# Rotary cross-attention followed by a capacity-limited top-two mixture of experts

A Trainium2 kernel in raw Bass, and a series of changes to it. Each change is traced through the code, then its result is given.

Sixteen batches of 256 tokens run through a software pipeline whose steps start at -4 and end at 17. TensorE, VectorE (DVE), ScalarE (ACT), GpSimd and the SP DMA queue work on several batches of it in one step. Many per-batch buffers come in pairs chosen by step parity, and explicit semaphore counts order every hand-over. GpSimd scatters each token's row, with its gate and a tag column, into per-expert queues in HBM, while SP stores the unrouted base sum to `out`. A second loop over eight experts loads each queue, runs the two-layer network in chunks of 512, 512 and 260 rows with operands split into high and low halves, and GpSimd adds the weighted rows to `out` by token number. Rows without a token are directed to rows of `out` from `ALL` on.

## The inputs

The reference program's inputs, by name, type and shape:

~~~text
x: float32 [16, 256, 128]
ctx_1024: float32 [16, 1601, 128]
L0_xattn_q_w: float32 [128, 128]
L0_xattn_q_b: float32 [128]
L0_xattn_k_w: float32 [128, 128]
L0_xattn_k_b: float32 [128]
L0_xattn_v_w: float32 [128, 128]
L0_xattn_v_b: float32 [128]
L0_xattn_o_w: float32 [128, 128]
L0_xattn_o_b: float32 [128]
L0_ffn_router_w: float32 [8, 128]
L0_ffn_w1: float32 [8, 128, 512]
L0_ffn_w2: float32 [8, 512, 128]
~~~

## The kernel

This version passes the check below. Parts that the changes do not touch are left out, as marked.

~~~python
from contextlib import ExitStack
import numpy as np
import concourse.bass as bass
from concourse import mybir
F32 = mybir.dt.float32
F32R = mybir.dt.float32r
BF16 = mybir.dt.bfloat16
I32 = mybir.dt.int32
U32 = mybir.dt.uint32
ALU = mybir.AluOpType
ACT = mybir.ActivationFunctionType
AX = mybir.AxisListType.X
P = 128
BATCHES = 16
TOKENS = 256
CONTEXT = 1601
DIM = 128
HEADS = 16
HD = DIM // HEADS
BLOCK = 64
TILES = TOKENS // P
GROUPS = HEADS // 4
UNITS = GROUPS * TILES
EXPERTS = 8
HIDDEN = 512
ALL = BATCHES * TOKENS
CAPACITY = int(1.25 * ALL * 2 / EXPERTS) + 1
QUEUE = 1344
INIT_P = 64
INIT_R = QUEUE // INIT_P
USED = 1284
ROW = DIM + 2
EPS = 1e-5
MASKED = -1e30
FAR = float(1 << 20)
PARTS = 3
PAIRS = 6
FLAG_ROW = PAIRS * HD
MAX_ROWS = FLAG_ROW + 1
CONST_ROWS = P - FLAG_ROW
MASK_ROW = 64
KEY_TILE = [0, 0, 1, 2]
BIAS_ROWS = 96
TAIL = USED - CAPACITY + 1
LEFT = EXPERTS * TAIL
CHUNKS = [512, 512, USED - 1024]
FC = HIDDEN // P
IDENT, COSQ, SINQ, COSK, SINK = 0, P, P + TOKENS, P + 2 * TOKENS, P + 3 * TOKENS
EXPERT = P + 4 * TOKENS
LIMIT = EXPERT + 8
START = LIMIT + 8
TOK = START + 8
CONSTS = TOK + 2
WQ, WQR, WK, WKR, WV, WO, WR = (n * DIM for n in range(7))
WEIGHTS = WR + EXPERTS
def build(nc, x, ctx_in, weights, col_bias, row_bias, consts, consts16, q_rows, k_rows, w1, w2, out):
    scr_q = nc.dram_tensor("q_scratch", [2, MASK_ROW, HEADS * TOKENS], BF16).ap()
    scr_k = nc.dram_tensor("k_scratch", [2, FLAG_ROW, HEADS * TOKENS], BF16).ap()
    queues = nc.dram_tensor("queues", [EXPERTS * QUEUE + 4 * TOKENS, ROW], F32).ap()
    NCH = len(CHUNKS)
    def tiles_of(c):
        return [(4 * c + t, t * P, min(P, CHUNKS[c] - t * P)) for t in range(-(-CHUNKS[c] // P))]
    def full_tiles(c):
        return [t for t in tiles_of(c) if t[2] == P]
    es = ExitStack()
    with es:
        def sb(name, shape, dt=F32):
            return es.enter_context(nc.sbuf_tensor(name, shape, dt))
        def two(name, shape, dt=F32):
            return [sb(f"{name}{n}", shape, dt) for n in range(2)]
        def sem(name):
            return es.enter_context(nc.semaphore(name))
        bank = [es.enter_context(nc.psum_tensor(f"bank{n}", [P, 512], F32)) for n in range(8)]
# ... lines 74 to 125 left out
        place = sb("place", [P, TILES, EXPERTS])
        over = sb("over", [P, TILES, EXPERTS])
        place2 = sb("place2", [P, TILES, EXPERTS])
        picked = sb("picked", [P, 2, TILES, EXPERTS])
        index = two("index", [P, 2 * TILES], I32)
        mask_rows = sb("mask_rows", [P, 3, TOKENS], BF16)
        empty = sb("empty", [INIT_P, INIT_R, ROW])
        xs = two("xs", [P, 11, ROW])
        row_gate = two("row_gate", [P, 11])
        row_token = two("row_token", [P, 11], I32)
        tokf = two("tokf", [P, 11])
        same = sb("same", [P, 2, 2 * P])
        twice = sb("twice", [P, 2])
# ... lines 139 to 152 left out
        with ExitStack() as packs:
            def pack_buffers(name, shape):
                return [packs.enter_context(nc.sbuf_tensor(f"{name}{n}", shape, BF16)) for n in range(2)]
# ... lines 156 to 160 left out
        left_same = sb("left_same", [LEFT, LEFT])
        left_yT = sb("left_yT", [P, LEFT])
        left_ys = sb("left_ys", [LEFT, 2, DIM])
        hid = two("hid", [P, FC, 512])
        hidp = two("hidp", [P, 2, FC, 512], F32R)
        S = {}
        for name in """consts_in masks_in pack_rows_in masks_made vbias_mm obias_s x_in c_in bias_s bias_made init_made spare_made init_out dump_out v_ones counted half_set
            stats1_s mv1_s var1_s rstd1_s xn1_s xt_mm xct_s q_mm k_mm roped_q roped_k qk_s part1 rest_s part2 part3
            scr_w packed0 packed1 packed2 packed3 a_mm max_s mparts mt_mm mt_s m_packed0 m_packed1 v_mm v_s b_mm prob_s pv_mm csb_s
            ct_mm rec_s norm_s ctxt_mm ctxt_s y_mm xr_in x1_s stats2_s mv2_s var2_s rstd2_s xn2_s
            tags_set rowcopy_s base_s tok_s base_out0 base_out1 xn2t_mm xn2t_s logit_mm top_s exp_gate gate_s both_s prefix_mm ranked
            router indexed xs_cleared past_dve past_pool past_sp scattered0 scattered1
            xs_first xs_rest xs_in vacant_s tags_s left_in left_set left_kept left_mm left_weighed left_ready left_added w_in w_hi w_lo xt2_mm xt_hi xt_lo up_mm silu_s h_hi h_lo down_mm yt_s yt_mm ys_s said_mm found paired meet_mm met added0 added1 added2""".split():
            S[name] = sem(name)
        block = es.enter_context(nc.Block())
        def after(eng, name, per, batch, n=None):
            n = per if n is None else n
            if isinstance(batch, int):
                if batch >= BATCHES:
                    batch, n = BATCHES - 1, per
                if batch * per + n <= 0:
                    return
            eng.wait_ge(S[name], batch * per + n)
        def after_same(eng, name, per, par, pair, ahead):
            n = pair + (par + ahead) // 2
            if not isinstance(n, int) or n >= 0:
                eng.wait_ge(S[f"{name}{(par + ahead) % 2}"], n * per + per)
        CONST_LOADS = 5 * 16
        PACK_ROWS = 6 * 16
        ROUTER = 8
        def apart(eng, name):
            eng.sem_inc(S[name], 1)
        def on(batch):
            return not isinstance(batch, int) or 0 <= batch < BATCHES
        FIRST, LOOP, END, LAST = -4, 2, 10, 18
        def steps(eng, body):
            for k in range(FIRST, LOOP):
                body(k, k % 2, k // 2)
            with eng.Fori(0, (END - LOOP) // 2) as n:
                body(n * 2 + LOOP, 0, n + LOOP // 2)
                body(n * 2 + (LOOP + 1), 1, n + LOOP // 2)
            for k in range(END, LAST):
                body(k, k % 2, k // 2)
        def experts(eng, body):
            for e in range(EXPERTS):
                body(e, e % 2)
        def chunk_done(eng, name, per, e, c, n=None):
            n = per if n is None else n
            v = (e * NCH + c) * per + n
            if isinstance(e, int) and v <= 0:
                return
            eng.wait_ge(S[name], v)
        def meets(e):
            return 2 <= e < EXPERTS
        def added_all(eng, e):
            for c in range(NCH):
                eng.wait_ge(S[f"added{c}"], e * (16 * len(full_tiles(c))))
        @block.sync
        def _(sp):
            def load_x(j, par):
# ... lines 221 to 225 left out
                apart(sp, "past_sp")
                sp.dma_start(xin[par][:], x[j, :, :].rearrange("(t p) c -> p t c", p=P)).then_inc(S["x_in"], 16)
            def load_context(j, par):
                if not on(j):
                    return
                after(sp, "xt_mm", 1, j - 1)
                apart(sp, "past_sp")
                sp.dma_start(cin[par][:], ctx_in[j, 0:TOKENS, :].rearrange("(t p) c -> p t c", p=P)).then_inc(S["c_in"], 16)
            load_x(0, 0)
            load_context(0, 0)
            sp.dma_start(cst[:], consts).then_inc(S["consts_in"], 16)
            sp.dma_start(wts[:], weights).then_inc(S["consts_in"], 16)
            sp.dma_start(cbias[:], col_bias).then_inc(S["consts_in"], 16)
            sp.dma_start(rbias[:], row_bias.unsqueeze(0).to_broadcast([P, DIM])).then_inc(S["consts_in"], 16)
            sp.dma_start(cst16[:], consts16).then_inc(S["consts_in"], 16)
            sp.dma_start(mask_rows[MASK_ROW:P, 0, :], q_rows[MASK_ROW - FLAG_ROW:, :]).then_inc(S["masks_in"], 16)
            sp.dma_start(mask_rows[MASK_ROW:P, 1:3, :], k_rows[MASK_ROW - FLAG_ROW:, :, :]).then_inc(S["masks_in"], 16)
            load_x(1, 1)
            for n in range(2):
                sp.dma_start(scr_q[n, FLAG_ROW:MASK_ROW, :].rearrange("r (h t) -> r h t", h=HEADS),
                             q_rows[0:MASK_ROW - FLAG_ROW, :].unsqueeze(1).to_broadcast(
                                 [MASK_ROW - FLAG_ROW, HEADS, TOKENS])).then_inc(S["pack_rows_in"], 16)
                for v in range(2):
                    sp.dma_start(k_pack[n][FLAG_ROW:MASK_ROW, v, :, :],
                                 k_rows[0:MASK_ROW - FLAG_ROW, v, :].unsqueeze(1).to_broadcast(
                                     [MASK_ROW - FLAG_ROW, HEADS, TOKENS])).then_inc(S["pack_rows_in"], 16)
            def empty_queues(first, last):
                for e in range(first, last):
                    sp.dma_start(queues[e * QUEUE:(e + 1) * QUEUE, :].rearrange("(p r) c -> p r c", p=INIT_P),
                                 empty[:]).then_inc(S["init_out"], 16)
            load_context(1, 1)
            sp.wait_ge(S["init_made"], 1)
            sp.dma_start(out[ALL:ALL + QUEUE, :].rearrange("(p r) c -> p r c", p=INIT_P),
                         empty[:, :, 0:DIM]).then_inc(S["dump_out"], 16)
            empty_queues(0, 2)
            REST_OF_QUEUES = [(2, 4), (4, 6), (6, 7), (7, 8)]
            def parts_out(j, par, s):
                if not on(j):
                    return
                to = (scr_q, scr_k)[s][par, 0:FLAG_ROW, :].rearrange("(n d) (h t) -> (d h) n t", n=PAIRS, h=HEADS)
                if s == 0:
                    for quarter in range(4):
                        after(sp, f"packed{quarter}", 32, j - 2)
                        apart(sp, "past_sp")
                    after(sp, "part3", 1, j)
                    apart(sp, "past_sp")
                    for part, at, times in ((0, 0, 3), (1, 3, 2), (2, 5, 1)):
                        sp.dma_start(to[:, at:at + times, :],
                                     parts[:, part, 0, :].unsqueeze(1).to_broadcast([P, times, TOKENS])
                                     ).then_inc(S["scr_w"], 16)
                else:
                    for at, run in ((0, 3), (3, 2), (5, 1)):
                        sp.dma_start(to[:, at:at + run, :], parts[:, 0:run, 1, :]).then_inc(S["scr_w"], 16)
            def pack(j, par, quarter):
                if not on(j):
                    return
                if quarter == 0:
                    after(sp, "scr_w", 96, j)
                    apart(sp, "past_sp")
                after(sp, "b_mm", UNITS, j - 2, 2 * quarter + 2)
                apart(sp, "past_sp")
                hs = slice(4 * quarter, 4 * quarter + 4)
                cs = slice(4 * quarter * TOKENS, (4 * quarter + 4) * TOKENS)
                sp.dma_start(q_pack[par][0:MASK_ROW, hs, :].rearrange("p h t -> p (h t)"), scr_q[par, :, cs]
                             ).then_inc(S[f"packed{quarter}"], 16)
                sp.dma_start(k_pack[par][0:FLAG_ROW, :, hs, :].rearrange("p v h t -> p v (h t)"),
                             scr_k[par, :, cs].unsqueeze(1).to_broadcast([FLAG_ROW, 2, 4 * TOKENS])
                             ).then_inc(S[f"packed{quarter}"], 16)
# ... lines 294 to 300 left out
            def body(k, par, pair):
                other = 1 - par
                if isinstance(k, int) and k == -2:
                    sp.wait_ge(S["pack_rows_in"], PACK_ROWS)
                pack(k + 1, other, 3)
                parts_out(k + 2, par, 0)
# ... lines 307 to 315 left out
                if on(k - 2):
                    after(sp, "base_s", 1, k - 2)
                    sp.dma_start(out[bass.ds((k - 2) * TOKENS, TOKENS), :].rearrange("(t p) c -> p t c", p=P),
                                 base[par][:]).then_inc(S[f"base_out{par}"], 16)
                if on(k):
                    after(sp, "x1_s", 1, k - 2)
                    apart(sp, "past_sp")
                    after(sp, "xr_in", 16, k - 1)
                    apart(sp, "past_sp")
                    sp.dma_start(xres[par][:], x[k, :, :].rearrange("(t p) c -> p t c", p=P)).then_inc(S["xr_in"], 16)
                pack(k + 2, par, 2)
                if isinstance(k, int) and -2 <= k < LOOP:
                    empty_queues(*REST_OF_QUEUES[k + 2])
            steps(sp, body)
            def load_expert(e, par):
                if isinstance(e, int) and e >= EXPERTS:
                    return
                if not isinstance(e, int) or e >= 2:
                    sp.wait_ge(S["tags_s"], (e - 1) * 2)
                    apart(sp, "past_sp")
                chunk_done(sp, "xt2_mm", 1, e - 1, 0)
                apart(sp, "past_sp")
                start = e * QUEUE
                full = queues[bass.ds(start, 10 * P), :].rearrange("(p t) c -> p t c", t=10)
                if isinstance(e, int) and e == 0:
                    sp.dma_start(xs[par][:, 0:4, :], full[:, 0:4, :]).then_inc(S["xs_first"], 16)
                    sp.dma_start(xs[par][:, 4:10, :], full[:, 4:10, :]).then_inc(S["xs_rest"], 16)
                else:
                    sp.dma_start(xs[par][:, 0:10, :], full).then_inc(S["xs_in"], 16)
                sp.dma_start(xs[par][0:USED - 10 * P, 10, :],
                             queues[bass.ds(start + 10 * P, USED - 10 * P), :]
                             ).then_inc(S["xs_rest" if isinstance(e, int) and e == 0 else "xs_in"], 16)
# ... lines 348 to 360 left out
            for n in range(2):
                sp.wait_ge(S[f"scattered{n}"], BATCHES // 2 * 2 * TILES * 16)
            load_expert(0, 0)
            for e in range(EXPERTS):
                sp.dma_start(left[TAIL * e:TAIL * (e + 1), :], queues[e * QUEUE + 10 * P:e * QUEUE + USED, DIM:DIM + 2]
                             ).then_inc(S["left_in"], 16)
            def body2(e, par):
                load_weights(e + 1, 1 - par)
                load_expert(e + 1, 1 - par)
            experts(sp, body2)
            sp.wait_ge(S["init_out"], 16 * EXPERTS)
            sp.wait_ge(S["dump_out"], 16)
            for n in range(2):
                sp.wait_ge(S[f"base_out{n}"], 16 * BATCHES // 2)
            added_all(sp, EXPERTS)
            sp.wait_ge(S["left_added"], 16)
        @block.tensor
        def _(pe):
            def mm(o, l, r, start=True, stop=True):
                return nc.tensor.matmul(o, l, r, start=start, stop=stop)
# ... lines 381 to 615 left out
                last.then_inc(S["meet_mm"], 1)
            def body2(e, par):
                first = isinstance(e, int) and e == 0
                for c in range(NCH):
                    s = (e_par(par) + c) % 2
                    hidden(e, par, c, s)
                    if c == 2:
                        results_across(e, 0, s)
                    if c < NCH - 1:
                        rows_across(e, par, c + 1)
                    else:
                        rows_across(e + 1, 1 - par, 0)
                    if c >= 1:
                        out_of_hidden(e, par, c - 1, 1 - s)
                    elif not first:
                        out_of_hidden(e - 1, 1 - par, NCH - 1, 1 - s)
                    if c < 2 and not first:
                        results_across(e - 1, c + 1, s)
                    if c == 2 and meets(e):
                        meeting_rows(e)
            def e_par(par):
                return par * NCH
            pe.wait_ge(S["scattered0"], BATCHES // 2 * 2 * TILES * 16)
            for n in range(10):
                mm(up[3][:], wts[:, WO:WO + DIM], wts[:, 0:512])
# ... lines 641 to 749 left out
            def body2(e, par):
                first = isinstance(e, int) and e == 0
                for c in range(NCH):
                    s = (par * NCH + c) % 2
                    for f in range(FC):
                        if f == 2:
                            if c < NCH - 1:
                                split_rows(e, c + 1, 1 - s)
                            else:
                                split_rows(e + 1, 0, 1 - s)
                        chunk_done(act, "up_mm", FC, e, c, f + 1)
                        chunk_done(act, "h_lo", FC, e, c - 2, f + 1)
                        nc.scalar.activation(hid[s][:, f, 0:CHUNKS[c]], up[f][:, 0:CHUNKS[c]], ACT.Silu
                                             ).then_inc(S["silu_s"], 1)
                        if f == 0:
                            chunk_done(act, "down_mm", 1, e, c - 2)
                        nc.scalar.activation(hidp[s][:, 0, f, 0:CHUNKS[c]], up[f][:, 0:CHUNKS[c]], ACT.Silu
                                             ).then_inc(S["h_hi"], 1)
                    if c >= 1:
                        copy_results(e, c - 1, 1 - s)
                    elif not first:
                        copy_results(e - 1, NCH - 1, 1 - s)
                    if c == 0:
                        split_weights(e + 1, 1 - par)
# ... lines 774 to 776 left out
        def _(dve):
# ... lines 778 to 780 left out
            def maximum(j, par, u):
                if not on(j):
                    return
                hg, i2 = divmod(u, TILES)
                after(dve, "a_mm", UNITS, j, u + 1)
                if u == 0:
                    after(dve, "mparts", 4, j - 2)
                v.reduce_max(maxima[par][:, 4 * hg:4 * hg + 4, i2],
                             ab[u % 2][:].rearrange("p (h c) -> p h c", c=P), AX).then_inc(S["max_s"], 1)
            def maximum_parts(j, par, half, n):
# ... lines 791 to 797 left out
                else:
                    after(dve, "mparts", 4, j, 2 * half + 1)
                    v.scalar_tensor_tensor(max_parts[half][:, 1, :, :], src, -1.0, max_parts[half][:, 0, :, :],
                                           ALU.mult, ALU.subtract).then_inc(S["mparts"], 1)
            def norm1(k, par, n):
                j = k + 4
# ... lines 804 to 817 left out
                elif n == 2:
                    after(dve, "mv1_s", 2, j)
                    after(dve, "rstd1_s", 1, j - 1)
                    v.tensor_scalar(var1[:], mv1[:, :, 1], EPS, None, ALU.add).then_inc(S["var1_s"], 1)
                else:
                    after(dve, "rstd1_s", 1, j)
                    after(dve, "xt_mm", 1, j - 2)
                    for t in range(TILES):
                        v.tensor_scalar(xn1[par][:, t, :], xin[par][:, t, :], mv1[:, t, 0:1], rstd1[:, t:t + 1],
                                        ALU.subtract, ALU.mult).then_inc(S["xn1_s"], 1)
            def norm2(k, par, n):
                j = k - 1
                if not on(j):
                    return
                if n == 0:
                    after(dve, "x1_s", 1, j)
                    after(dve, "mv2_s", 2, j - 1)
                    for t in range(TILES):
                        v.bn_stats(stats2[:, t, :], x1[1 - par][:, t, :]).then_inc(S["stats2_s"], 1)
                elif n == 1:
                    after(dve, "stats2_s", 2, j)
# ... lines 839 to 843 left out
                else:
                    after(dve, "mv2_s", 2, j)
                    after(dve, "rstd2_s", 1, j - 1)
                    v.tensor_scalar(var2[:], mv2[:, :, 1], EPS, None, ALU.add).then_inc(S["var2_s"], 1)
            def normalise_result(k, par, pair, t):
                j = k - 2
                if not on(j):
                    return
                if t == 0:
                    after(dve, "rstd2_s", 1, j)
                    after_same(dve, "scattered", 64, par, pair, -4)
                    after_same(dve, "base_out", 16, par, pair, -4)
                v.tensor_scalar(rows[par][:, 0, t, 0:DIM], x1[par][:, t, :], mv2[:, t, 0:1], rstd2[:, t:t + 1],
                                ALU.subtract, ALU.mult).then_inc(S["xn2_s"], 1)
            def base_and_tags(k, par):
                j = k - 2
                if not on(j):
                    return
                dve.wait_ge(S["tags_set"], 6)
                v.tensor_tensor(rows[par][:, :, :, DIM + 1], rows[par][:, :, :, DIM + 1], tag_step[:], ALU.add
                                ).then_inc(S["tok_s"], 1)
                after(dve, "xn2_s", 2, j)
                v.tensor_tensor(base[par][:], x1[par][:], rows[par][:, 0, :, 0:DIM], ALU.add).then_inc(S["base_s"], 1)
            def context(k):
                j = k - 1
                if not on(j):
                    return
                sums = [m[:].rearrange("p (h c) -> p h c", c=32) for m in (m0, m1)]
                for t in range(TILES):
                    after(dve, "ct_mm", 2, j, t + 1)
                    if t == 0:
                        after(dve, "norm_s", 2, j - 1)
                    v.reciprocal(recip[t][:], sums[t][:, :, HD]).then_inc(S["rec_s"], 1)
                after(dve, "ctxt_mm", 1, j - 1)
                for t in range(TILES):
                    after(dve, "rec_s", 2, j, t + 1)
                    v.tensor_tensor(ctxn[:, t, :].rearrange("p (h c) -> p h c", c=HD), sums[t][:, :, 0:HD],
                                    recip[t][:].unsqueeze(2).to_broadcast([P, HEADS, HD]), ALU.mult
                                    ).then_inc(S["norm_s"], 1)
            def rope(k, name, mms, m, which, c0, b0, i):
# ... lines 884 to 888 left out
                v.scalar_tensor_tensor((straight, turned)[i][:, which, :], m[:, i * TOKENS:(i + 1) * TOKENS],
                                       cbias[:, b0 + i:b0 + i + 1], cst[:, c0 + i * TOKENS:c0 + (i + 1) * TOKENS],
                                       ALU.add, ALU.mult).then_inc(S[name], 1)
            def route(k, par, n):
                j = k - 2
                if not on(j):
                    return
                def done(ins):
                    ins.then_inc(S["router"], 1)
                def need(count):
                    after(dve, "router", ROUTER, j, count)
                if n == 0:
# ... lines 901 to 920 left out
                elif n == 3:
                    need(3)
                    after(dve, "prefix_mm", 1, j - 1)
                    v.tensor_tensor(both16[:], chosen[:, 0, :, :], chosen[:, 1, :, :], ALU.add).then_inc(S["both_s"], 1)
                elif n == 4:
                    after(dve, "prefix_mm", 1, j)
                    dve.wait_ge(S["counted"], 5)
                    after(dve, "ranked", 1, j - 1)
                    done(v.tensor_tensor(place[:], m0[:, 0:16].rearrange("p (t e) -> p t e", t=TILES),
                                         count[:].unsqueeze(1).to_broadcast([P, TILES, EXPERTS]), ALU.add))
                    need(4)
                    done(v.tensor_tensor(over[:], place[:], cst[:, LIMIT:LIMIT + 8].unsqueeze(1).to_broadcast(
                        [P, TILES, EXPERTS]), ALU.is_ge))
                    v.tensor_tensor(count[:], count[:], m0[:, 16:24], ALU.add).then_inc(S["ranked"], 1)
                elif n == 5:
                    need(5)
# ... lines 937 to 947 left out
            def masks(n):
                if n == 0:
                    dve.wait_ge(S["masks_in"], 32)
                for dst, src in ((q_pack[n], 0), (k_pack[n][:, 0], 1), (k_pack[n][:, 1], 2)):
                    v.tensor_copy(dst[MASK_ROW:P], mask_rows[MASK_ROW:P, src, :].unsqueeze(1).to_broadcast(
                        [P - MASK_ROW, HEADS, TOKENS])).then_inc(S["masks_made"], 1)
            def start():
                dve.wait_ge(S["vbias_mm"], 1)
                v.tensor_tensor(rbias[:], rbias[:], cb[:, 0:DIM], ALU.add).then_inc(S["obias_s"], 1)
            def bias_parts(n):
                dve.wait_ge(S["obias_s"], 1)
                if n == 0:
                    v.memset(bias_rows[:], 0.0).then_inc(S["bias_made"], 1)
                    v.tensor_copy(rbias16[:, 0, :], rbias[:]).then_inc(S["bias_s"], 1)
                    dve.wait_ge(S["bias_s"], 1)
                    v.tensor_tensor(rbias_rest[:, 0, :], rbias[:], rbias16[:, 0, :], ALU.subtract).then_inc(S["bias_s"], 1)
                    dve.wait_ge(S["bias_s"], 2)
                    v.tensor_copy(rbias16[:, 1, :], rbias_rest[:, 0, :]).then_inc(S["bias_s"], 1)
                    dve.wait_ge(S["bias_s"], 3)
                    v.tensor_tensor(rbias_rest[:, 1, :], rbias_rest[:, 0, :], rbias16[:, 1, :], ALU.subtract
                                    ).then_inc(S["bias_s"], 1)
                else:
                    dve.wait_ge(S["bias_s"], 4)
                    dve.wait_ge(S["bias_made"], 1)
                    for row, src in ((0, rbias), (32, rbias_rest[:, 0, :]), (64, rbias_rest[:, 1, :])):
                        v.tensor_copy(bias_rows[row:row + 1, :, :],
                                      src[row:row + 1, :].unsqueeze(1).to_broadcast([1, TILES, DIM])
                                      ).then_inc(S["bias_made"], 1)
            def body(k, par, pair):
                other = 1 - par
                maximum(k + 1, other, 1)
                norm1(k, par, 0)
                normalise_result(k, par, pair, 0)
                normalise_result(k, par, pair, 1)
                maximum(k + 1, other, 2)
                base_and_tags(k, par)
                norm1(k, par, 1)
                maximum(k + 1, other, 3)
                context(k)
                maximum_parts(k + 1, other, 0, 0)
                norm1(k, par, 2)
                maximum_parts(k + 1, other, 0, 1)
# ... lines 990 to 1027 left out
            def rest_of_rows(e, c, s):
                if isinstance(e, int) and e >= EXPERTS:
                    return
                chunk_done(dve, "xt_hi", 1, e, c)
                v.tensor_tensor(xTp[s][:, 1, 0:CHUNKS[c]], xt[:, 0:CHUNKS[c]], xTp[s][:, 0, 0:CHUNKS[c]].bitcast(F32),
                                ALU.subtract).then_inc(S["xt_lo"], 1)
            def rest_of_weights(e, par):
                if isinstance(e, int) and e >= EXPERTS:
                    return
                dve.wait_ge(S["w_hi"], 2 * e + 2)
                v.tensor_tensor(w1p[par][:, 1, :], w1raw[par][:], w1p[par][:, 0, :].bitcast(F32), ALU.subtract
                                ).then_inc(S["w_lo"], 1)
                v.tensor_tensor(w2p[par][:, 1, :, :], w2raw[par][:], w2p[par][:, 0, :, :].bitcast(F32), ALU.subtract
                                ).then_inc(S["w_lo"], 1)
            def tags(e, par):
                if isinstance(e, int) and e == 0:
                    dve.wait_ge(S["xs_first"], 16)
                    dve.wait_ge(S["xs_rest"], 32)
                else:
                    dve.wait_ge(S["xs_in"], e * 32)
                if not isinstance(e, int) or e > 0:
                    added_all(dve, e - 1)
                apart(dve, "past_dve")
                weight, tag = xs[par][:, :, DIM], xs[par][:, :, DIM + 1]
                def done(ins):
                    ins.then_inc(S["vacant_s"], 1)
                done(v.tensor_scalar(total[0][:], weight, 1.0, None, ALU.add))
                done(v.scalar_tensor_tensor(vacant[:], tag, 0.0, spare[:], ALU.is_equal, ALU.mult))
                done(v.scalar_tensor_tensor(number[:], tag, -1.0, tag, ALU.mult, ALU.max))
                done(v.scalar_tensor_tensor(share[:], tag, 0.0, weight, ALU.is_ge, ALU.max))
                dve.wait_ge(S["vacant_s"], e * 6 + 1)
                apart(dve, "past_dve")
                done(v.reciprocal(total[1][:], total[0][:]))
                dve.wait_ge(S["vacant_s"], e * 6 + 4)
                apart(dve, "past_dve")
                done(v.scalar_tensor_tensor(tokf[par][:], number[:], -1.0, vacant[:], ALU.add, ALU.add))
                dve.wait_ge(S["vacant_s"], e * 6 + 5)
                apart(dve, "past_dve")
                v.tensor_tensor(row_gate[par][:], share[:], total[1][:], ALU.mult).then_inc(S["tags_s"], 1)
                dve.wait_ge(S["vacant_s"], e * 6 + 6)
                apart(dve, "past_dve")
                v.tensor_copy(row_token[par][:], tokf[par][:]).then_inc(S["tags_s"], 1)
            def find_meetings(e, par):
# ... lines 1071 to 1080 left out
                apart(dve, "past_dve")
                v.tensor_tensor(twice_far[:], twice[:], spare[:, 0:2], ALU.mult).then_inc(S["paired"], 1)
                dve.wait_ge(S["tags_s"], 2 * e + 2)
                apart(dve, "past_dve")
                dve.wait_ge(S["paired"], 3 * m - 1)
                apart(dve, "past_dve")
                v.tensor_tensor(row_token[par][:, 0:2], tokf[par][:, 0:2], twice_far[:], ALU.max
                                ).then_inc(S["paired"], 1)
            def add_meetings(e):
                dve.wait_ge(S["meet_mm"], e - 1)
                chunk_done(dve, "ys_s", 1, e - 1, NCH - 1)
                v.tensor_tensor(ys[2][:].rearrange("p t c -> p (t c)"), ys[2][:].rearrange("p t c -> p (t c)"),
                                yt[:, 0:2 * P], ALU.add).then_inc(S["met"], 1)
            def weigh_results(e, par, c, s):
                chunk_done(dve, "yt_mm", 1, e, c)
                if isinstance(e, int) or c == 0:
                    dve.wait_ge(S["tags_s"], 2 * e + 2)
                if not isinstance(e, int) or e >= 1:
                    dve.wait_ge(S[f"added{c}"], e * (16 * len(full_tiles(c))))
                full = full_tiles(c)
                t0, m = full[0][0], len(full)
                v.tensor_tensor(ys[c][:, 0:m, :], yt[:, 0:m * DIM].rearrange("p (t c) -> p t c", c=DIM),
                                row_gate[par][:, t0:t0 + m].unsqueeze(2).to_broadcast([P, m, DIM]), ALU.mult
                                ).then_inc(S["ys_s"], 1)
# ... lines 1105 to 1129 left out
                dve.wait_ge(S["left_mm"], 2)
                v.tensor_tensor(left_ys[:, 0, :], up1[0:LEFT, 0:DIM], gate_l.to_broadcast([LEFT, DIM]), ALU.mult
                                ).then_inc(S["left_weighed"], 1)
                dve.wait_ge(S["left_mm"], 3)
                v.tensor_copy(left_ys[:, 1, :], up2[0:LEFT, 0:DIM]).then_inc(S["left_ready"], 1)
            up0, up1, up2 = bank[0:3]
            rest_of_weights(0, 0)
            rest_of_rows(0, 0, 0)
            def body2(e, par):
                first = isinstance(e, int) and e == 0
                for c in range(NCH):
                    s = (par * NCH + c) % 2
                    for f in range(FC):
                        if f == 2:
                            if c < NCH - 1:
                                rest_of_rows(e, c + 1, 1 - s)
                            else:
                                rest_of_rows(e + 1, 0, 1 - s)
                        if f == 3 and c == 2:
                            weigh_results(e, par, 0, s)
                        chunk_done(dve, "silu_s", FC, e, c, f + 1)
                        chunk_done(dve, "h_hi", FC, e, c, f + 1)
                        v.tensor_tensor(hidp[s][:, 1, f, 0:CHUNKS[c]], hid[s][:, f, 0:CHUNKS[c]],
                                        hidp[s][:, 0, f, 0:CHUNKS[c]].bitcast(F32), ALU.subtract
                                        ).then_inc(S["h_lo"], 1)
                    if c < 2 and not first:
                        weigh_results(e - 1, 1 - par, c + 1, s)
                    if c == 2 and meets(e):
                        add_meetings(e)
                    if c == 0:
                        rest_of_weights(e + 1, 1 - par)
                    if c == 1:
                        tags(e, par)
                        if meets(e):
                            find_meetings(e, par)
                    if first and c == 2:
                        left_tags()
            dve.wait_ge(S["spare_made"], 2)
            experts(dve, body2)
            e = EXPERTS - 1
# ... lines 1170 to 1174 left out
        def _(pool):
            g = nc.gpsimd
            g.memset(half_neg[:], -0.5).then_inc(S["half_set"], 1)
            g.memset(empty[:], 0.0).then_inc(S["init_made"], 1)
            g.iota(spare_i[:], pattern=[[1, 11]], base=ALL + 1, channel_multiplier=10).then_inc(S["spare_made"], 1)
            pool.wait_ge(S["spare_made"], 1)
            g.tensor_copy(spare[:], spare_i[:]).then_inc(S["spare_made"], 1)
            pool.wait_ge(S["half_set"], 1)
            def scale_of_input(j):
                if on(j):
                    after(pool, "var1_s", 1, j)
                    after(pool, "xn1_s", 2, j - 1)
                    g.tensor_tensor(rstd1[:], var1[:], half_neg[:], ALU.pow).then_inc(S["rstd1_s"], 1)
            def rows_out(k, par):
                j = k - 2
                pool.wait_ge(S["init_out"], 16 * EXPERTS)
                after(pool, "gate_s", 1, j)
                after(pool, "exp_gate", 1, j)
                after(pool, "rowcopy_s", 1, j)
                after(pool, "tok_s", 1, j)
                apart(pool, "past_pool")
                for n in range(2 * TILES):
                    g.indirect_dma_start(queues, bass.IndirectOffsetOnAxis(ap=index[par][:, n:n + 1], axis=0),
                                         rows[par][:, n // TILES, n % TILES, :], None, compute_op=ALU.add
                                         ).then_inc(S[f"scattered{par}"], 16)
                    if n == 2:
                        scale_of_input(k + 5)
            def start():
                for n in range(2):
                    g.memset(v_sb[n][:], 0.0).then_inc(S["v_ones"], 1)
                for n in range(2):
                    g.memset(xs[n][:, 10, :], 0.0).then_inc(S["xs_cleared"], 1)
                pool.wait_ge(S["v_ones"], 2)
                for n in range(2):
                    g.memset(v_sb[n][:, :, :, HD:2 * HD], 1.0).then_inc(S["v_ones"], 1)
                pool.wait_ge(S["consts_in"], CONST_LOADS)
                g.tensor_copy(count[:], cst[:, START:START + 8]).then_inc(S["counted"], 1)
                for n in range(2):
                    for choice in range(2):
                        g.tensor_scalar(nowhere[n][:, choice * TILES:(choice + 1) * TILES], cst[:, TOK:TOK + TILES], 2.0,
                                        float(EXPERTS * QUEUE + 2 * TOKENS * n + choice), ALU.mult, ALU.add
                                        ).then_inc(S["counted"], 1)
                for n in range(2):
                    for choice, sign in enumerate((1.0, -1.0)):
                        g.tensor_scalar(rows[n][:, choice, :, DIM + 1], cst[:, TOK:TOK + TILES], sign,
                                        sign * (1 + TOKENS * (n - 2)), ALU.mult, ALU.add).then_inc(S["tags_set"], 1)
                for choice, sign in enumerate((1.0, -1.0)):
                    g.memset(tag_step[:, choice, :], sign * 2 * TOKENS).then_inc(S["tags_set"], 1)
                pool.wait_ge(S["tags_set"], 6)
            def body(k, par, pair):
                if isinstance(k, int) and k == FIRST:
                    scale_of_input(k + 4)
                    start()
                if on(k + 3):
                    after(pool, "roped_q", 2, k + 3)
                    after(pool, "roped_k", 2, k + 3)
                    after(pool, "part1", 1, k + 2)
                    after(pool, "rest_s", 1, k + 2)
                    g.tensor_tensor(qk[:], straight[:], turned[:], ALU.add).then_inc(S["qk_s"], 1)
                    after(pool, "part1", 1, k + 3)
                    after(pool, "part2", 1, k + 2)
                    g.tensor_tensor(rest[:], qk[:], parts[:, 0, :, :], ALU.subtract).then_inc(S["rest_s"], 1)
                if on(k + 3):
                    after(pool, "part2", 1, k + 3)
                    g.tensor_tensor(parts[:, 2, :, :], rest[:], parts[:, 1, :, :], ALU.subtract).then_inc(S["part3"], 1)
                if on(k - 1):
                    after(pool, "var2_s", 1, k - 1)
                    after(pool, "xn2_s", 2, k - 2)
                    g.tensor_tensor(rstd2[:], var2[:], half_neg[:], ALU.pow).then_inc(S["rstd2_s"], 1)
                if on(k - 2):
                    rows_out(k, par)
                else:
                    scale_of_input(k + 5)
            steps(pool, body)
            for n in range(2):
                pool.wait_ge(S[f"base_out{n}"], 16 * BATCHES // 2)
            pool.wait_ge(S["dump_out"], 16)
            def body2(e, par):
                for c in range(NCH):
                    s = (par * NCH + c) % 2
                    chunk_done(pool, "ys_s", 1, e, c)
                    if c == 0:
                        pool.wait_ge(S["tags_s"], 2 * e + 2)
                    if c == 0 and meets(e):
                        pool.wait_ge(S["added0"], e * (16 * len(full_tiles(0))))
                        pool.wait_ge(S["added1"], e * (16 * len(full_tiles(1))))
                        pool.wait_ge(S["paired"], 3 * (e - 1))
                    elif c == 0 and e > 0:
                        added_all(pool, e)
                    if c == NCH - 1 and meets(e + 1):
                        pool.wait_ge(S["met"], e)
                    apart(pool, "past_pool")
                    for t, col, n in full_tiles(c):
                        if t == 2 and meets(e):
                            pool.wait_ge(S["added2"], e * (16 * len(full_tiles(2))))
                            apart(pool, "past_pool")
                        g.indirect_dma_start(out, bass.IndirectOffsetOnAxis(
                            ap=row_token[par][0:n, t:t + 1], axis=0),
                            ys[c][0:n, col // P, :], None, compute_op=ALU.add).then_inc(S[f"added{c}"], 16)
            experts(pool, body2)
            added_all(pool, EXPERTS)
            pool.wait_ge(S["left_ready"], 1)
            g.indirect_dma_start(out, bass.IndirectOffsetOnAxis(ap=left_index[:, 0:1], axis=0),
                                 left_ys[:, 1, :], None, compute_op=ALU.add).then_inc(S["left_added"], 16)
            pool.wait_ge(S["left_added"], 16)
def shape_constants():
# ... lines 1281 to 1313 left out
def kernel(x, ctx_1024, L0_xattn_q_w, L0_xattn_q_b, L0_xattn_k_w, L0_xattn_k_b, L0_xattn_v_w, L0_xattn_v_b,
# ... lines 1315 to 1336 left out
    ins = [nc.dram_tensor(n, a.shape, mybir.dt.from_np(a.dtype), kind="ExternalInput").ap() for n, a in arrays.items()]
    out = nc.dram_tensor("out", [ALL + QUEUE, DIM], F32, kind="ExternalOutput").ap()
# ... lines 1339 to 1342 left out
~~~

## The check

Each version is built for the chip and then run in the instruction-level simulator with its race detector on. The run must end, and the outputs must be finite and agree with the reference within bounds. A version can fail by a data race (a PSUM bank conflict among them), a semaphore race, a deadlock, NaN or inf, wrong values, a read of memory that it has not written, or a refusal by the build. The simulator fills memory that was never written with NaN and refuses most reads of bytes that still belong to an earlier tile.

## Change 1, to the kernel above

This one passes the check and is taken as given; a later change starts from it.

~~~diff
--- before.py
+++ after.py
@@ -855,15 +855,6 @@
                     after_same(dve, "base_out", 16, par, pair, -4)
                 v.tensor_scalar(rows[par][:, 0, t, 0:DIM], x1[par][:, t, :], mv2[:, t, 0:1], rstd2[:, t:t + 1],
                                 ALU.subtract, ALU.mult).then_inc(S["xn2_s"], 1)
-            def base_and_tags(k, par):
-                j = k - 2
-                if not on(j):
-                    return
-                dve.wait_ge(S["tags_set"], 6)
-                v.tensor_tensor(rows[par][:, :, :, DIM + 1], rows[par][:, :, :, DIM + 1], tag_step[:], ALU.add
-                                ).then_inc(S["tok_s"], 1)
-                after(dve, "xn2_s", 2, j)
-                v.tensor_tensor(base[par][:], x1[par][:], rows[par][:, 0, :, 0:DIM], ALU.add).then_inc(S["base_s"], 1)
             def context(k):
                 j = k - 1
                 if not on(j):
@@ -980,7 +971,6 @@
                 normalise_result(k, par, pair, 0)
                 normalise_result(k, par, pair, 1)
                 maximum(k + 1, other, 2)
-                base_and_tags(k, par)
                 norm1(k, par, 1)
                 maximum(k + 1, other, 3)
                 context(k)
@@ -1185,7 +1175,7 @@
                     after(pool, "var1_s", 1, j)
                     after(pool, "xn1_s", 2, j - 1)
                     g.tensor_tensor(rstd1[:], var1[:], half_neg[:], ALU.pow).then_inc(S["rstd1_s"], 1)
-            def rows_out(k, par):
+            def rows_out(k, par, between):
                 j = k - 2
                 pool.wait_ge(S["init_out"], 16 * EXPERTS)
                 after(pool, "gate_s", 1, j)
@@ -1199,6 +1189,9 @@
                                          ).then_inc(S[f"scattered{par}"], 16)
                     if n == 2:
                         scale_of_input(k + 5)
+                    if n == 1 and isinstance(k, int) and k == BATCHES:
+                        pool.wait_ge(S[f"scattered{1 - par}"], (BATCHES // 2 - 1) * 2 * TILES * 16)
+                        between(1 - par)
             def start():
                 for n in range(2):
                     g.memset(v_sb[n][:], 0.0).then_inc(S["v_ones"], 1)
@@ -1222,6 +1215,19 @@
                     g.memset(tag_step[:, choice, :], sign * 2 * TOKENS).then_inc(S["tags_set"], 1)
                 pool.wait_ge(S["tags_set"], 6)
             def body(k, par, pair):
+                last_steps = isinstance(k, int) and k >= BATCHES
+                def base_of_output():
+                    g.tensor_tensor(base[par][:], x1[par][:], rows[par][:, 0, :, 0:DIM], ALU.add).then_inc(S["base_s"], 1)
+                def token_numbers(p):
+                    g.tensor_tensor(rows[p][:, :, :, DIM + 1], rows[p][:, :, :, DIM + 1], tag_step[:], ALU.add
+                                    ).then_inc(S["tok_s"], 1)
+                if on(k - 2):
+                    after(pool, "xn2_s", 2, k - 2)
+                    apart(pool, "past_pool")
+                    if not last_steps:
+                        base_of_output()
+                    if not last_steps or k == BATCHES:
+                        token_numbers(par)
                 if isinstance(k, int) and k == FIRST:
                     scale_of_input(k + 4)
                     start()
@@ -1242,9 +1248,11 @@
                     after(pool, "xn2_s", 2, k - 2)
                     g.tensor_tensor(rstd2[:], var2[:], half_neg[:], ALU.pow).then_inc(S["rstd2_s"], 1)
                 if on(k - 2):
-                    rows_out(k, par)
+                    rows_out(k, par, token_numbers)
                 else:
                     scale_of_input(k + 5)
+                if last_steps and on(k - 2):
+                    base_of_output()
             steps(pool, body)
             for n in range(2):
                 pool.wait_ge(S[f"base_out{n}"], 16 * BATCHES // 2)
~~~

## Change 2, to the kernel above

~~~diff
--- before.py
+++ after.py
@@ -1152,10 +1152,10 @@
                         v.tensor_tensor(hidp[s][:, 1, f, 0:CHUNKS[c]], hid[s][:, f, 0:CHUNKS[c]],
                                         hidp[s][:, 0, f, 0:CHUNKS[c]].bitcast(F32), ALU.subtract
                                         ).then_inc(S["h_lo"], 1)
-                    if c < 2 and not first:
+                    if c >= 2 and not first:
+                        weigh_results(e, par, c - 2, s)
+                    elif not first:
                         weigh_results(e - 1, 1 - par, c + 1, s)
-                    if c == 2 and meets(e):
-                        add_meetings(e)
                     if c == 0:
                         rest_of_weights(e + 1, 1 - par)
                     if c == 1:
~~~

The change adds a `weigh_results` call for chunk 0 after the third chunk of every expert but the first, and removes the call of `add_meetings`. Two things are to be checked: whether `ys_s` rises exactly once per chunk in the order its waiters count, and whether `met` reaches every value that GpSimd waits for before it scatters `ys[2]`.

The loop line `if f == 3 and c == 2:` still calls `weigh_results(e, par, 0, s)` for every expert. The added line at c = 2 calls `weigh_results(e, par, c - 2, s)`, which is chunk 0 again. At expert 1 DVE therefore writes `ys[0]`, does one subtraction into `hidp`, and writes `ys[0]` again. The second call's waits (`yt_mm` 4, `tags_s` 4, `added0` 64) were all passed by the first, and the waits between are for ACT's `silu_s` and `h_hi`. DVE does not wait for the first write's `ys_s` between the two, so the two writes of `ys[0]` are unordered: a race. `ys_s` also reaches 5 where chunk 0 should leave 4, and GpSimd, released at 4, may scatter `ys[0]` during the rewrite.

The increment of `met` sits in `add_meetings`, which the loop no longer calls, while GpSimd waits for `met` 1 at chunk 2 of expert 1. This second fault comes later: that wait follows `ys_s` 6, counted only in DVE's pass for expert 2.

Verdict: it fails with a data race.

Result: the version failed with a data race.

~~~text
RaceCondition: Single-core race (core 0)
WRITE(ys0) without proper synchronization with prior op WRITE(ys0) which is DVE instruction #893, but this WRITE is only synchronized with DVE instructions through #888.
Prior Instruction I-8101 : DVE TensorTensor wait:S[added0]>=64 out=[dt.float32@ys0_set:[[512, 128], [1, 512]]] in=[dt.float32@bank6_set:[[512, 128], [1, 512]], dt.float32@row_gate1_set:[[11, 128], [1, 4], [0, 128]]] op=AluOpType.mult  update:S[ys_s]++1
Current Instruction I-8108 : DVE TensorTensor wait:S[added0]>=64 out=[dt.float32@ys0_set:[[512, 128], [1, 512]]] in=[dt.float32@bank6_set:[[512, 128], [1, 512]], dt.float32@row_gate1_set:[[11, 128], [1, 4], [0, 128]]] op=AluOpType.mult  update:S[ys_s]++1
~~~

## Change 3, on top of change 1

This one passes the check and is taken as given; a later change starts from it.

~~~diff
--- before.py
+++ after.py
@@ -164,7 +164,7 @@
         hid = two("hid", [P, FC, 512])
         hidp = two("hidp", [P, 2, FC, 512], F32R)
         S = {}
-        for name in """consts_in masks_in pack_rows_in masks_made vbias_mm obias_s x_in c_in bias_s bias_made init_made spare_made init_out dump_out v_ones counted half_set
+        for name in """consts_in masks_in pack_rows_in masks_made vbias_mm obias_s x_in c_in bias_s bias_made init_made spare_made init_out v_ones counted half_set
             stats1_s mv1_s var1_s rstd1_s xn1_s xt_mm xct_s q_mm k_mm roped_q roped_k qk_s part1 rest_s part2 part3
             scr_w packed0 packed1 packed2 packed3 a_mm max_s mparts mt_mm mt_s m_packed0 m_packed1 v_mm v_s b_mm prob_s pv_mm csb_s
             ct_mm rec_s norm_s ctxt_mm ctxt_s y_mm xr_in x1_s stats2_s mv2_s var2_s rstd2_s xn2_s
@@ -255,8 +255,6 @@
                                  empty[:]).then_inc(S["init_out"], 16)
             load_context(1, 1)
             sp.wait_ge(S["init_made"], 1)
-            sp.dma_start(out[ALL:ALL + QUEUE, :].rearrange("(p r) c -> p r c", p=INIT_P),
-                         empty[:, :, 0:DIM]).then_inc(S["dump_out"], 16)
             empty_queues(0, 2)
             REST_OF_QUEUES = [(2, 4), (4, 6), (6, 7), (7, 8)]
             def parts_out(j, par, s):
@@ -369,7 +367,6 @@
                 load_expert(e + 1, 1 - par)
             experts(sp, body2)
             sp.wait_ge(S["init_out"], 16 * EXPERTS)
-            sp.wait_ge(S["dump_out"], 16)
             for n in range(2):
                 sp.wait_ge(S[f"base_out{n}"], 16 * BATCHES // 2)
             added_all(sp, EXPERTS)
@@ -1185,8 +1182,7 @@
                 apart(pool, "past_pool")
                 for n in range(2 * TILES):
                     g.indirect_dma_start(queues, bass.IndirectOffsetOnAxis(ap=index[par][:, n:n + 1], axis=0),
-                                         rows[par][:, n // TILES, n % TILES, :], None, compute_op=ALU.add
-                                         ).then_inc(S[f"scattered{par}"], 16)
+                                         rows[par][:, n // TILES, n % TILES, :], None).then_inc(S[f"scattered{par}"], 16)
                     if n == 2:
                         scale_of_input(k + 5)
                     if n == 1 and isinstance(k, int) and k == BATCHES:
@@ -1256,7 +1252,6 @@
             steps(pool, body)
             for n in range(2):
                 pool.wait_ge(S[f"base_out{n}"], 16 * BATCHES // 2)
-            pool.wait_ge(S["dump_out"], 16)
             def body2(e, par):
                 for c in range(NCH):
                     s = (par * NCH + c) % 2
~~~

## Change 4, to the kernel above

~~~diff
--- before.py
+++ after.py
@@ -619,7 +619,7 @@
                 for c in range(NCH):
                     s = (e_par(par) + c) % 2
                     hidden(e, par, c, s)
-                    if c == 2:
+                    if first and c == 2:
                         results_across(e, 0, s)
                     if c < NCH - 1:
                         rows_across(e, par, c + 1)
~~~

The change makes the Tensor engine call `results_across` for chunk 0 in the third chunk of the first expert only. Two things are to be checked: whether `yt` holds chunk 0's transposed results of every later expert when `weigh_results` reads it, and whether `yt_mm` reaches each count that its waiters need.

`results_across` fills `yt` and counts `yt_mm` once per chunk. Expert 0's third chunk makes it 1; expert 1's first two chunks make it 2 and 3 through `results_across(e - 1, c + 1, s)`. In expert 1's third chunk the call is now skipped, so `yt` keeps chunk 2 of expert 0.

DVE still runs `weigh_results(e, par, 0, s)` at f = 3 of that chunk for every expert. There `chunk_done(dve, "yt_mm", 1, e, c)` asks 1·3 + 0 + 1 = 4 against 3, and DVE stops. Behind this wait in DVE's order is the f = 3 subtraction into `hidp`, which gives `h_lo` its (3 + 2)·4 + 4 = 24th increment.

TensorE's next `yt_mm` increment is chunk 1 of expert 1, issued in expert 2's first chunk. Ahead of it stands `out_of_hidden(e - 1, 1 - par, NCH - 1, 1 - s)`, the product over expert 1's chunk 2, whose `hidp` is complete only at `h_lo` 24. TensorE needs DVE's subtraction, DVE needs TensorE's fourth count, and neither moves. GpSimd waits behind them for `ys_s` 4.

Verdict: it deadlocks.

Result: the version deadlocked.

~~~text
DeadlockException: Deadlock detected!
simulate(): machine quiescent with 11 timeline(s) still parked — deadlock:
  Core 0: DVE waits for PE, PE waits for DVE.
  The program has branches, so an instruction said to be still to come may never run.
  Core 0: DVE is stuck at I-8052 (EventSemaphore, just before kernel.py:1102): yt_mm (Sem211) is 3 and must be >= 4. PE I-4433 (Matmult, kernel.py:609) would add 1, but comes 7 instructions after I-4425, where PE is stuck; 13 more instructions would add to it.
  Core 0: PE is stuck at I-4425 (Matmult, kernel.py:380): h_lo (Sem208) is 23 and must be >= 24. DVE I-8056 (TensorTensor, kernel.py:1152) would add 1, but comes 3 instructions after I-8052, where DVE is stuck; 72 more instructions would add to it.
[cut]
~~~

## Change 5, to the kernel above

~~~diff
--- before.py
+++ after.py
@@ -26,8 +26,9 @@
 ALL = BATCHES * TOKENS
 CAPACITY = int(1.25 * ALL * 2 / EXPERTS) + 1
 QUEUE = 1344
-INIT_P = 64
-INIT_R = QUEUE // INIT_P
+INIT_R = 16
+BLOCKS = 5
+CLEARED_IN = {-1: (0,), 0: (1, 2), 1: (3, 4)}
 USED = 1284
 ROW = DIM + 2
 EPS = 1e-5
@@ -129,7 +130,7 @@
         picked = sb("picked", [P, 2, TILES, EXPERTS])
         index = two("index", [P, 2 * TILES], I32)
         mask_rows = sb("mask_rows", [P, 3, TOKENS], BF16)
-        empty = sb("empty", [INIT_P, INIT_R, ROW])
+        empty = sb("empty", [P, INIT_R, ROW])
         xs = two("xs", [P, 11, ROW])
         row_gate = two("row_gate", [P, 11])
         row_token = two("row_token", [P, 11], I32)
@@ -164,7 +165,7 @@
         hid = two("hid", [P, FC, 512])
         hidp = two("hidp", [P, 2, FC, 512], F32R)
         S = {}
-        for name in """consts_in masks_in pack_rows_in masks_made vbias_mm obias_s x_in c_in bias_s bias_made init_made spare_made init_out dump_out v_ones counted half_set
+        for name in """consts_in masks_in pack_rows_in masks_made vbias_mm obias_s x_in c_in bias_s bias_made init_made spare_made init_out v_ones counted half_set
             stats1_s mv1_s var1_s rstd1_s xn1_s xt_mm xct_s q_mm k_mm roped_q roped_k qk_s part1 rest_s part2 part3
             scr_w packed0 packed1 packed2 packed3 a_mm max_s mparts mt_mm mt_s m_packed0 m_packed1 v_mm v_s b_mm prob_s pv_mm csb_s
             ct_mm rec_s norm_s ctxt_mm ctxt_s y_mm xr_in x1_s stats2_s mv2_s var2_s rstd2_s xn2_s
@@ -249,16 +250,7 @@
                     sp.dma_start(k_pack[n][FLAG_ROW:MASK_ROW, v, :, :],
                                  k_rows[0:MASK_ROW - FLAG_ROW, v, :].unsqueeze(1).to_broadcast(
                                      [MASK_ROW - FLAG_ROW, HEADS, TOKENS])).then_inc(S["pack_rows_in"], 16)
-            def empty_queues(first, last):
-                for e in range(first, last):
-                    sp.dma_start(queues[e * QUEUE:(e + 1) * QUEUE, :].rearrange("(p r) c -> p r c", p=INIT_P),
-                                 empty[:]).then_inc(S["init_out"], 16)
             load_context(1, 1)
-            sp.wait_ge(S["init_made"], 1)
-            sp.dma_start(out[ALL:ALL + QUEUE, :].rearrange("(p r) c -> p r c", p=INIT_P),
-                         empty[:, :, 0:DIM]).then_inc(S["dump_out"], 16)
-            empty_queues(0, 2)
-            REST_OF_QUEUES = [(2, 4), (4, 6), (6, 7), (7, 8)]
             def parts_out(j, par, s):
                 if not on(j):
                     return
@@ -324,8 +316,6 @@
                     apart(sp, "past_sp")
                     sp.dma_start(xres[par][:], x[k, :, :].rearrange("(t p) c -> p t c", p=P)).then_inc(S["xr_in"], 16)
                 pack(k + 2, par, 2)
-                if isinstance(k, int) and -2 <= k < LOOP:
-                    empty_queues(*REST_OF_QUEUES[k + 2])
             steps(sp, body)
             def load_expert(e, par):
                 if isinstance(e, int) and e >= EXPERTS:
@@ -368,8 +358,7 @@
                 load_weights(e + 1, 1 - par)
                 load_expert(e + 1, 1 - par)
             experts(sp, body2)
-            sp.wait_ge(S["init_out"], 16 * EXPERTS)
-            sp.wait_ge(S["dump_out"], 16)
+            sp.wait_ge(S["init_out"], 16 * (BLOCKS + 1))
             for n in range(2):
                 sp.wait_ge(S[f"base_out{n}"], 16 * BATCHES // 2)
             added_all(sp, EXPERTS)
@@ -1187,7 +1176,7 @@
                     g.tensor_tensor(rstd1[:], var1[:], half_neg[:], ALU.pow).then_inc(S["rstd1_s"], 1)
             def rows_out(k, par):
                 j = k - 2
-                pool.wait_ge(S["init_out"], 16 * EXPERTS)
+                pool.wait_ge(S["init_out"], 16 * (BLOCKS + 1))
                 after(pool, "gate_s", 1, j)
                 after(pool, "exp_gate", 1, j)
                 after(pool, "rowcopy_s", 1, j)
@@ -1195,10 +1184,18 @@
                 apart(pool, "past_pool")
                 for n in range(2 * TILES):
                     g.indirect_dma_start(queues, bass.IndirectOffsetOnAxis(ap=index[par][:, n:n + 1], axis=0),
-                                         rows[par][:, n // TILES, n % TILES, :], None, compute_op=ALU.add
-                                         ).then_inc(S[f"scattered{par}"], 16)
+                                         rows[par][:, n // TILES, n % TILES, :], None).then_inc(S[f"scattered{par}"], 16)
                     if n == 2:
                         scale_of_input(k + 5)
+            def clear(block):
+                if block == 0:
+                    pool.wait_ge(S["init_made"], 1)
+                    tails = queues[0:EXPERTS * QUEUE, :].rearrange("(e r) c -> e r c", e=EXPERTS)[:, 10 * P:USED, :]
+                    g.dma_start(tails, empty[0:EXPERTS, 0:USED - 10 * P, :]).then_inc(S["init_out"], 16)
+                for_all = queues[0:EXPERTS * QUEUE, :].rearrange("(e r) c -> e r c", e=EXPERTS)
+                part = for_all[:, block * 16 * INIT_R:(block + 1) * 16 * INIT_R, :]
+                g.dma_start(part.rearrange("e (p r) c -> e p (r c)", p=16), empty[:].rearrange("q r c -> q (r c)")
+                            ).then_inc(S["init_out"], 16)
             def start():
                 for n in range(2):
                     g.memset(v_sb[n][:], 0.0).then_inc(S["v_ones"], 1)
@@ -1237,6 +1234,9 @@
                 if on(k + 3):
                     after(pool, "part2", 1, k + 3)
                     g.tensor_tensor(parts[:, 2, :, :], rest[:], parts[:, 1, :, :], ALU.subtract).then_inc(S["part3"], 1)
+                if isinstance(k, int) and k in CLEARED_IN:
+                    for block in CLEARED_IN[k]:
+                        clear(block)
                 if on(k - 1):
                     after(pool, "var2_s", 1, k - 1)
                     after(pool, "xn2_s", 2, k - 2)
@@ -1248,7 +1248,6 @@
             steps(pool, body)
             for n in range(2):
                 pool.wait_ge(S[f"base_out{n}"], 16 * BATCHES // 2)
-            pool.wait_ge(S["dump_out"], 16)
             def body2(e, par):
                 for c in range(NCH):
                     s = (par * NCH + c) % 2
~~~

The change clears the queues with GpSimd DMAs in five blocks plus the tails, makes the scatters into `queues` plain writes, and leaves `out` beyond `ALL` uncleared. Two things are to be checked: whether `clear` zeroes every row later loaded before any scatter passes its `init_out` wait, and whether plain writes and the uncleared `out` rows leave the returned values unchanged.

Each block covers 16·`INIT_R` = 256 rows of all eight queues, 128 partitions of 16 rows. Five blocks cover rows 0 to 1279, and `tails` covers rows `10 * P` to `USED` − 1, 1280 to 1283. `load_expert` and the `left` loads read only these 1,284 rows of a queue; rows 1284 to 1343 are not loaded. Block 0 first waits `init_made`, so `empty` is zero. `CLEARED_IN` places all clears in GpSimd's steps −1, 0 and 1, and the first scatter is in step 2. `rows_out` waits 16·(5 + 1) = 96, the total of the six DMAs, which is reached only when all have landed.

`place` adds ranks to a `count` that grows by every batch's totals, so a slot is given once, and refused rows go to `nowhere` offsets from `EXPERTS * QUEUE` on. One row written over zeros equals one row added to them. In `out`, filled slots address token rows below `ALL`, stored by SP and awaited through `base_out0` and `base_out1` at 128. Vacant slots address `ALL` + 10p + t, and repeated rows a `spare` row, so adds to uncleared rows reach no token row.

Verdict: it passes the check.

Result: the version passed the check.

## Change 6, to the kernel above

~~~diff
--- before.py
+++ after.py
@@ -1145,7 +1145,7 @@
                                 rest_of_rows(e, c + 1, 1 - s)
                             else:
                                 rest_of_rows(e + 1, 0, 1 - s)
-                        if f == 3 and c == 2:
+                        if f == 3 and first and c == 2:
                             weigh_results(e, par, 0, s)
                         chunk_done(dve, "silu_s", FC, e, c, f + 1)
                         chunk_done(dve, "h_hi", FC, e, c, f + 1)
~~~

The change limits the Vector engine's `weigh_results` call for chunk 0, made inside the third chunk's loop, to the first expert. Two things are to be checked: whether `ys_s` reaches every count that its waiters need for the later experts, and whether `ys[0]` holds the current expert's weighted rows whenever GpSimd scatters from it.

`ys_s` rises once in each `weigh_results`. Expert 0's third chunk gives 1, and expert 1's first two chunks give 2 and 3 for chunks 1 and 2 of expert 0. The call at f = 3 of expert 1's third chunk, which gave 4, is now skipped. DVE's next call is in expert 2's first chunk, `weigh_results(e - 1, 1 - par, c + 1, s)`, chunk 1 of expert 1. Its `chunk_done(dve, "yt_mm", 1, e, c)` asks 3 + 1 + 1 = 5.

TensorE has put chunk 0 of expert 1 into `yt`, so `yt_mm` is 4. Every chunk uses the same `yt`, read from column 0, so chunk 1 may replace chunk 0 only after DVE's read of chunk 0, which is marked by `ys_s` 4. TensorE waits for that count before its fifth `yt_mm` increment. DVE would give it only behind its wait for `yt_mm` 5. The circle is closed.

`ys[0]` still holds expert 0's rows. GpSimd's `chunk_done(pool, "ys_s", 1, e, c)` for chunk 0 of expert 1 also asks 4, so it stops before scattering them.

Verdict: it deadlocks.

Result: the version deadlocked.

~~~text
DeadlockException: Deadlock detected!
simulate(): machine quiescent with 13 timeline(s) still parked — deadlock:
  Core 0: PE waits for DVE, DVE waits for PE.
  The program has branches, so an instruction said to be still to come may never run.
  Core 0: PE is stuck at I-4436 (Matmult, kernel.py:609): ys_s (Sem212) is 3 and must be >= 4. DVE I-8118 (TensorTensor, kernel.py:1102) would add 1, but comes 1 instruction after I-8117, where DVE is stuck; 13 more instructions would add to it.
  Core 0: DVE is stuck at I-8117 (EventSemaphore, just before kernel.py:1102): yt_mm (Sem211) is 4 and must be >= 5. PE I-4439 (Matmult, kernel.py:609) would add 1, but comes 3 instructions after I-4436, where PE is stuck; 19 more instructions would add to it.
[cut]
~~~

## Change 7, on top of change 3

~~~diff
--- before.py
+++ after.py
@@ -129,7 +129,11 @@
         picked = sb("picked", [P, 2, TILES, EXPERTS])
         index = two("index", [P, 2 * TILES], I32)
         mask_rows = sb("mask_rows", [P, 3, TOKENS], BF16)
-        empty = sb("empty", [INIT_P, INIT_R, ROW])
+        empty = sb("empty", [EXPERTS, TAIL, ROW])
+        slot_i = sb("slot_i", [P, EXPERTS, 10], I32)
+        slot = sb("slot", [P, EXPERTS, 10])
+        filled = sb("filled", [P, EXPERTS, 10])
+        keep = sb("keep", [P, EXPERTS, 10], I32)
         xs = two("xs", [P, 11, ROW])
         row_gate = two("row_gate", [P, 11])
         row_token = two("row_token", [P, 11], I32)
@@ -164,7 +168,7 @@
         hid = two("hid", [P, FC, 512])
         hidp = two("hidp", [P, 2, FC, 512], F32R)
         S = {}
-        for name in """consts_in masks_in pack_rows_in masks_made vbias_mm obias_s x_in c_in bias_s bias_made init_made spare_made init_out v_ones counted half_set
+        for name in """consts_in masks_in pack_rows_in masks_made vbias_mm obias_s x_in c_in bias_s bias_made init_made spare_made init_out slots_made filled_s keep_s xs_kept v_ones counted half_set
             stats1_s mv1_s var1_s rstd1_s xn1_s xt_mm xct_s q_mm k_mm roped_q roped_k qk_s part1 rest_s part2 part3
             scr_w packed0 packed1 packed2 packed3 a_mm max_s mparts mt_mm mt_s m_packed0 m_packed1 v_mm v_s b_mm prob_s pv_mm csb_s
             ct_mm rec_s norm_s ctxt_mm ctxt_s y_mm xr_in x1_s stats2_s mv2_s var2_s rstd2_s xn2_s
@@ -249,14 +253,10 @@
                     sp.dma_start(k_pack[n][FLAG_ROW:MASK_ROW, v, :, :],
                                  k_rows[0:MASK_ROW - FLAG_ROW, v, :].unsqueeze(1).to_broadcast(
                                      [MASK_ROW - FLAG_ROW, HEADS, TOKENS])).then_inc(S["pack_rows_in"], 16)
-            def empty_queues(first, last):
-                for e in range(first, last):
-                    sp.dma_start(queues[e * QUEUE:(e + 1) * QUEUE, :].rearrange("(p r) c -> p r c", p=INIT_P),
-                                 empty[:]).then_inc(S["init_out"], 16)
             load_context(1, 1)
             sp.wait_ge(S["init_made"], 1)
-            empty_queues(0, 2)
-            REST_OF_QUEUES = [(2, 4), (4, 6), (6, 7), (7, 8)]
+            tails = queues[0:EXPERTS * QUEUE, :].rearrange("(e r) c -> e r c", e=EXPERTS)[:, 10 * P:USED, :]
+            sp.dma_start(tails, empty[:]).then_inc(S["init_out"], 16)
             def parts_out(j, par, s):
                 if not on(j):
                     return
@@ -322,8 +322,6 @@
                     apart(sp, "past_sp")
                     sp.dma_start(xres[par][:], x[k, :, :].rearrange("(t p) c -> p t c", p=P)).then_inc(S["xr_in"], 16)
                 pack(k + 2, par, 2)
-                if isinstance(k, int) and -2 <= k < LOOP:
-                    empty_queues(*REST_OF_QUEUES[k + 2])
             steps(sp, body)
             def load_expert(e, par):
                 if isinstance(e, int) and e >= EXPERTS:
@@ -1026,12 +1024,28 @@
                                 ).then_inc(S["w_lo"], 1)
                 v.tensor_tensor(w2p[par][:, 1, :, :], w2raw[par][:], w2p[par][:, 0, :, :].bitcast(F32), ALU.subtract
                                 ).then_inc(S["w_lo"], 1)
-            def tags(e, par):
-                if isinstance(e, int) and e == 0:
+            def places():
+                after(dve, "ranked", 1, BATCHES - 1)
+                dve.wait_ge(S["slots_made"], 2)
+                v.tensor_tensor(filled[:], slot[:], count[:].unsqueeze(2).to_broadcast([P, EXPERTS, 10]), ALU.is_lt
+                                ).then_inc(S["filled_s"], 1)
+                dve.wait_ge(S["filled_s"], 1)
+                v.tensor_scalar(keep[:], filled[:], -1.0, None, ALU.mult).then_inc(S["keep_s"], 1)
+            def keep_rows(e, par, t0=0, t1=10):
+                if e >= EXPERTS:
+                    return
+                if e == 0 and t0 == 0:
+                    dve.wait_ge(S["keep_s"], 1)
                     dve.wait_ge(S["xs_first"], 16)
+                elif e == 0:
                     dve.wait_ge(S["xs_rest"], 32)
                 else:
                     dve.wait_ge(S["xs_in"], e * 32)
+                xi = xs[par][:, t0:t1, :].bitcast(I32)
+                v.tensor_tensor(xi, xi, keep[:, e, t0:t1].unsqueeze(2).to_broadcast([P, t1 - t0, ROW]), ALU.bitwise_and
+                                ).then_inc(S["xs_kept"], 1)
+            def tags(e, par):
+                dve.wait_ge(S["xs_kept"], e + 2)
                 if not isinstance(e, int) or e > 0:
                     added_all(dve, e - 1)
                 apart(dve, "past_dve")
@@ -1120,7 +1134,10 @@
                 dve.wait_ge(S["left_mm"], 3)
                 v.tensor_copy(left_ys[:, 1, :], up2[0:LEFT, 0:DIM]).then_inc(S["left_ready"], 1)
             up0, up1, up2 = bank[0:3]
+            places()
             rest_of_weights(0, 0)
+            keep_rows(0, 0, 0, 4)
+            keep_rows(0, 0, 4, 10)
             rest_of_rows(0, 0, 0)
             def body2(e, par):
                 first = isinstance(e, int) and e == 0
@@ -1145,6 +1162,7 @@
                         add_meetings(e)
                     if c == 0:
                         rest_of_weights(e + 1, 1 - par)
+                        keep_rows(e + 1, 1 - par)
                     if c == 1:
                         tags(e, par)
                         if meets(e):
@@ -1166,6 +1184,10 @@
             g.iota(spare_i[:], pattern=[[1, 11]], base=ALL + 1, channel_multiplier=10).then_inc(S["spare_made"], 1)
             pool.wait_ge(S["spare_made"], 1)
             g.tensor_copy(spare[:], spare_i[:]).then_inc(S["spare_made"], 1)
+            g.iota(slot_i[:].rearrange("p e t -> p (e t)"), pattern=[[QUEUE, EXPERTS], [1, 10]], base=0,
+                   channel_multiplier=10).then_inc(S["slots_made"], 1)
+            pool.wait_ge(S["slots_made"], 1)
+            g.tensor_copy(slot[:], slot_i[:]).then_inc(S["slots_made"], 1)
             pool.wait_ge(S["half_set"], 1)
             def scale_of_input(j):
                 if on(j):
@@ -1174,7 +1196,7 @@
                     g.tensor_tensor(rstd1[:], var1[:], half_neg[:], ALU.pow).then_inc(S["rstd1_s"], 1)
             def rows_out(k, par, between):
                 j = k - 2
-                pool.wait_ge(S["init_out"], 16 * EXPERTS)
+                pool.wait_ge(S["init_out"], 16)
                 after(pool, "gate_s", 1, j)
                 after(pool, "exp_gate", 1, j)
                 after(pool, "rowcopy_s", 1, j)
~~~

The change clears only the queue tails in memory and has `keep_rows` zero the unfilled rows of `xs` by a bitwise AND with a mask built from `count`. Two things are to be checked: whether `slot` compared with the final `count` marks exactly the rows that were scattered, and whether every reader of `xs`, `rows_across` included, is ordered after `keep_rows` has masked the rows it reads.

`slot` is `QUEUE`·e + 10p + t, the row order of `full`. `places` waits for all 16 `ranked` increments, so `count` is final; `keep` is −1 below it and 0 elsewhere, and an AND with 0 clears any bits. `keep_rows` counts `xs_kept`, and the only wait on this new semaphore is in `tags`. No TensorE line changes, so the first `rows_across`, of expert 0's chunk 0, is not ordered after the mask: a fault, but not the first.

The version it starts from cleared whole queues. Now one DMA clears only rows 1280 to 1283 of each. At most 4096·2 = 8,192 rows are scattered, while `load_expert` reads 8·1,280 = 10,240 rows ahead of the tails, so 2,048 or more were never written. Loads begin with `xs[par][:, 0:4, :]` of queue 0, rows 10p to 10p + 3 for every p. Any unfilled rows among them are NaN in `queues` itself, and `keep_rows` waits `xs_first`, so the load reads them before any mask or TensorE read. A chip would not be harmed by that load alone. SP's closing wait for `init_out` 128, against 16, comes later still.

Verdict: it produces NaN or inf.

Result: the version produced NaN or inf.

~~~text
NonfiniteError: queues has 21840 nan elements, 32.8125%
~~~
